# A change to a kernel

A Trainium2 kernel in Tile for eight cores. Each change is traced through the code before it is run; then its result is given, and at the end why.

## The reference

~~~python
import numpy as np
import jax
import jax.numpy as jnp
def _softmax(x, axis=-1):
    return jax.nn.softmax(x, axis=axis)
def _gelu(x):
    return jax.nn.gelu(x, approximate=True)
def _silu(x):
    return jax.nn.silu(x)
def _sigmoid(x):
    return jax.nn.sigmoid(x)
def _layernorm(x, axis=-1, eps=1e-05):
    m = jnp.mean(x, axis=axis, keepdims=True)
    v = jnp.var(x, axis=axis, keepdims=True)
    return (x - m) / jnp.sqrt(v + eps)
def _scatter_add(tgt, idx, src, axis=0):
    return tgt.at[idx].add(src)
def _segment_sum(src, seg, n):
    return jax.ops.segment_sum(src, seg, n)
kernel_name = 'mk_macaron_d1_jaxref_r4_16e6c2'
def setup_float32(seed: int=0):
    np.random.seed(seed)
    _w = jnp.asarray
    def _L0_attn_setup():
        import jax, jax.numpy as jnp
        import numpy as np
        B, T, C = (4, 1024, 256)
        H = 16
        LS = 64
        EPS = 1e-06
        def rmsnorm(x, w):
            xf = x.astype(jnp.float32)
            y = xf * jax.lax.rsqrt(jnp.mean(xf * xf, axis=-1, keepdims=True) + EPS)
            return y.astype(x.dtype) * w
        key = jax.random.key(0)
        k1, k2, k3 = jax.random.split(key, 3)
        x = jax.random.normal(k1, (B, T, C), dtype=jnp.float32)
        w_qkv = jax.random.normal(k2, (C, 3 * C), dtype=jnp.float32) * (1.0 / np.sqrt(C))
        ln_w = jnp.ones((C,), dtype=jnp.float32)
        w_proj = jax.random.normal(k3, (C, C), dtype=jnp.float32) * (1.0 / np.sqrt(C))
        return {'x': x, 'w_qkv': w_qkv, 'ln_w': ln_w, 'w_proj': w_proj}
    _L0_attn_in = _L0_attn_setup()
    def _L0_ffn_setup():
        import jax, jax.numpy as jnp
        import numpy as np
        B, S, H = (4, 512, 256)
        E, K = (8, 2)
        I_R, I_S = (4 * H, 8 * H)
        CAP_FACTOR = 1.25
        SCALE = 1.0
        key = jax.random.key(0)
        ks = jax.random.split(key, 9)
        std = 0.02
        return {'x': jax.random.normal(ks[0], (B, S, H), jnp.float32), 'router_w': std * jax.random.normal(ks[1], (E, H), jnp.float32), 'rg': std * jax.random.normal(ks[2], (E, H, I_R), jnp.float32), 'ru': std * jax.random.normal(ks[3], (E, H, I_R), jnp.float32), 'rd': std * jax.random.normal(ks[4], (E, I_R, H), jnp.float32), 'sg': std * jax.random.normal(ks[5], (H, I_S), jnp.float32), 'su': std * jax.random.normal(ks[6], (H, I_S), jnp.float32), 'sd': std * jax.random.normal(ks[7], (I_S, H), jnp.float32)}
    _L0_ffn_in = _L0_ffn_setup()
    _d = {'L0_attn_x': _L0_attn_in['x'], 'L0_attn_w_qkv': _L0_attn_in['w_qkv'], 'L0_attn_ln_w': _L0_attn_in['ln_w'], 'L0_attn_w_proj': _L0_attn_in['w_proj'], 'L0_ffn_router_w': _L0_ffn_in['router_w'], 'L0_ffn_rg': _L0_ffn_in['rg'], 'L0_ffn_ru': _L0_ffn_in['ru'], 'L0_ffn_rd': _L0_ffn_in['rd'], 'L0_ffn_sg': _L0_ffn_in['sg'], 'L0_ffn_su': _L0_ffn_in['su'], 'L0_ffn_sd': _L0_ffn_in['sd']}
    _x0 = _d['L0_attn_x']
    _d['L0_attn_x'] = jax.random.normal(jax.random.fold_in(jax.random.key(0), 1), (2, 2048, 256), dtype=_x0.dtype)
    del _x0
    return _d
def reference_float32(L0_attn_x, L0_attn_w_qkv, L0_attn_ln_w, L0_attn_w_proj, L0_ffn_router_w, L0_ffn_rg, L0_ffn_ru, L0_ffn_rd, L0_ffn_sg, L0_ffn_su, L0_ffn_sd):
    def _L0_attn_ref(x, w_qkv, ln_w, w_proj):
        import jax, jax.numpy as jnp
        import numpy as np
        B, T, C = (4, 1024, 256)
        H = 16
        LS = 64
        EPS = 1e-06
        def rmsnorm(x, w):
            xf = x.astype(jnp.float32)
            y = xf * jax.lax.rsqrt(jnp.mean(xf * xf, axis=-1, keepdims=True) + EPS)
            return y.astype(x.dtype) * w
        Bx, Tx, Cx = x.shape
        ng = Tx // LS
        hd = Cx // H
        xg = x.reshape(Bx, ng, LS, Cx)
        qkv = jnp.einsum('bglc,cd->bgld', xg, w_qkv)
        q, k, v = jnp.split(qkv, 3, axis=-1)
        q = rmsnorm(q, ln_w)
        k = rmsnorm(k, ln_w)
        q = q.reshape(Bx, ng, LS, H, hd).transpose(0, 1, 3, 2, 4)
        k = k.reshape(Bx, ng, LS, H, hd).transpose(0, 1, 3, 2, 4)
        v = v.reshape(Bx, ng, LS, H, hd).transpose(0, 1, 3, 2, 4)
        scale = 1.0 / np.sqrt(hd)
        att = jnp.einsum('bghqd,bghkd->bghqk', q, k) * scale
        causal = jnp.tril(jnp.ones((LS, LS), dtype=bool))
        att = jnp.where(causal, att, -jnp.finfo(att.dtype).max)
        att = jax.nn.softmax(att, axis=-1)
        y = jnp.einsum('bghqk,bghkd->bghqd', att, v)
        y = y.transpose(0, 1, 3, 2, 4).reshape(Bx, Tx, Cx)
        return jnp.einsum('btc,cd->btd', y, w_proj)
    def _L0_ffn_ref(x, router_w, rg, ru, rd, sg, su, sd):
        import jax, jax.numpy as jnp
        import numpy as np
        B, S, H = (4, 512, 256)
        E, K = (8, 2)
        I_R, I_S = (4 * H, 8 * H)
        CAP_FACTOR = 1.25
        SCALE = 1.0
        b, s, h = x.shape
        T = b * s
        capacity = max(int(CAP_FACTOR * T / E), 1)
        xf = x.reshape(T, h)
        eps = jnp.finfo(x.dtype).eps
        xn = xf * jax.lax.rsqrt(jnp.mean(xf * xf, axis=-1, keepdims=True) + eps)
        logits = xn @ router_w.T
        probs = jax.nn.softmax(logits, axis=-1)
        topk_p, topk_i = jax.lax.top_k(probs, K)
        rw = topk_p / jnp.sum(topk_p, axis=-1, keepdims=True)
        one_hot = jax.nn.one_hot(topk_i, E, dtype=x.dtype)
        mask = one_hot.sum(1)
        wdense = (one_hot * rw[..., None]).sum(1)
        sel = mask.T.astype(bool)
        order = jnp.argsort(~sel, axis=1, stable=True)
        dispatch = order[:, :capacity]
        count = sel.sum(axis=1)
        valid = (jnp.arange(capacity)[None, :] < count[:, None]).astype(x.dtype)
        xg = xf[dispatch]
        gate = jax.nn.silu(jnp.einsum('ech,ehi->eci', xg, rg))
        up = jnp.einsum('ech,ehi->eci', xg, ru)
        eout = jnp.einsum('eci,eih->ech', gate * up, rd)
        w = jnp.take_along_axis(wdense.T, dispatch, axis=1)
        contrib = eout * (w * valid)[..., None]
        routed = jnp.zeros_like(xf).at[dispatch.reshape(-1)].add(contrib.reshape(-1, h))
        shared = jax.nn.silu(x @ sg) * (x @ su) @ sd
        return shared + SCALE * routed.reshape(b, s, h)
    x = L0_attn_x
    x = x + 0.5 * _L0_ffn_ref(_layernorm(x, axis=-1), L0_ffn_router_w, L0_ffn_rg, L0_ffn_ru, L0_ffn_rd, L0_ffn_sg, L0_ffn_su, L0_ffn_sd)
    x = x + _L0_attn_ref(_layernorm(x, axis=-1), L0_attn_w_qkv, L0_attn_ln_w, L0_attn_w_proj)
    x = x + 0.5 * _L0_ffn_ref(_layernorm(x, axis=-1), L0_ffn_router_w, L0_ffn_rg, L0_ffn_ru, L0_ffn_rd, L0_ffn_sg, L0_ffn_su, L0_ffn_sd)
    return x
_drawn_inputs = setup_float32
def setup_float32(seed=0):
    import zlib
    import numpy as np
    out = dict(_drawn_inputs(seed))
    spreads = {'L0_attn_ln_w': (1.0, 0.2)}
    factors = {'L0_ffn_router_w': 3.758, 'L0_ffn_rg': 3.293, 'L0_ffn_ru': 3.254, 'L0_ffn_rd': 3.248}
    for name, (base, spread) in spreads.items():
        noise = np.random.default_rng([zlib.crc32(name.encode()), seed]).standard_normal(out[name].shape)
        drawn = base * np.exp(spread * noise) if base else spread * noise
        out[name] = jnp.asarray(drawn.astype(out[name].dtype))
    for name, factor in factors.items():
        out[name] = (out[name] * factor).astype(out[name].dtype)
    return out
def setup_inputs():
    return {k: jnp.asarray(v).astype(jnp.bfloat16) for k, v in setup_float32(0).items()}
def reference(**inputs):
    out = reference_float32(**{k: v.astype(jnp.float32) for k, v in inputs.items()})
    return jax.tree.map(lambda v: v.astype(jnp.bfloat16), out)
~~~

## The kernel

This version passes the check below. Parts that the changes do not touch are left out, as marked.

~~~python
import numpy as np
import ml_dtypes
import concourse.bass as bass
from concourse import mybir
F32 = mybir.dt.float32
BF = mybir.dt.bfloat16
FH = mybir.dt.float16
I32 = mybir.dt.int32
U32 = mybir.dt.uint32
ALU = mybir.AluOpType
ACTF = mybir.ActivationFunctionType
AX = mybir.AxisListType.X
GROUPS = [list(range(8))]
# ... lines 14 to 25 left out
def _constants():
# ... lines 27 to 35 left out
    before = np.zeros((128, 15, 4, 8), np.float32)
# ... lines 37 to 59 left out
    hmask = np.repeat(hm, 64, axis=1)
# ... lines 61 to 78 left out
def kernel(tc, ins, outs):
# ... lines 80 to 87 left out
    with (
        tc.sbuf_pool(name="const", bufs=1) as cp,
        tc.sbuf_pool(name="wts", bufs=1) as wp,
        tc.sbuf_pool(name="per", bufs=1) as pp,
        tc.sbuf_pool(name="work", bufs=2) as wk,
        tc.psum_pool(name="ps", bufs=2) as ps,
    ):
        pid = nc.vector.partition_id()
        xb = pp.tile([128, 4, 256], BF, name="xb")
# ... lines 97 to 99 left out
        cb = cp.tile([128, cb_np.shape[1]], BF, name="cb")
# ... lines 101 to 103 left out
        ch = cp.tile([128, ch_np.shape[1]], FH, name="ch")
# ... lines 105 to 109 left out
        beforec = cb[0:32, 416:896]
        identh = ch[:, 0:128]
        iota0 = ch[:, 128:256]
        rowid = ch[:, 256:288]
        hmaskc = ch[:, 288:800]
        scanm = cf[:, 0:32]
        iota5 = cf[:, 32:37]
        ebase = cf[:, 37:69]
        iota8 = cf[:, 69:77]
        mhalf = cf[:, 77:85]
        onesf = cf[:, 85:213]
        rw = cp.tile([8, 256], BF, name="rw")
        nc.sync.dma_start(out=rw[:], in_=ins["L0_ffn_router_w"][:, :])
        lnw = cp.tile([128, 2], BF, name="lnw")
        nc.scalar.dma_start(out=lnw[:], in_=ins["L0_attn_ln_w"].rearrange("(k p) -> p k", p=128))
        w_sg = wp.tile([128, 2, 2048], BF, name="w_sg")
        w_su = wp.tile([128, 2, 2048], BF, name="w_su")
        w_sd = wp.tile([128, 16, 256], BF, name="w_sd")
        w_rg = wp.tile([128, 2, 1024], BF, name="w_rg")
        w_ru = wp.tile([128, 2, 1024], BF, name="w_ru")
        w_rd = wp.tile([128, 8, 256], BF, name="w_rd")
        w_qkv = wp.tile([128, 2, 768], BF, name="w_qkv")
        w_pr = wp.tile([128, 2, 256], BF, name="w_pr")
        ca = cp.tile([128, ca_np.shape[1]], BF, name="ca")
        causal = ca[:, 0:512]
        basel = ca[0:96, 512:1536].rearrange("p (a c) -> p a c", a=8)
        baser = ca[:, 1536:2048].rearrange("p (t c) -> p t c", t=4)
        sg_v = ins["L0_ffn_sg"].rearrange("(k p) i -> p k i", p=128)
        su_v = ins["L0_ffn_su"].rearrange("(k p) i -> p k i", p=128)
        for c in range(2):
            s = slice(c * 1024, (c + 1) * 1024)
            nc.sync.dma_start(out=w_sg[:, :, s], in_=sg_v[:, :, s])
            nc.sync.dma_start(out=w_su[:, :, s], in_=su_v[:, :, s])
        def hold(w, src):
            nc.gpsimd.tensor_copy(w[(slice(0, 1), 0, slice(0, 1))], src)
        def load_routed(src):
            for w, n in ((w_rg, "rg"), (w_ru, "ru"), (w_rd, "rd")):
                hold(w, src)
                nc.sync.dma_start(out=w[:], in_=ins["L0_ffn_" + n][0].rearrange("(k p) i -> p k i", p=128))
        def load_rest(src):
            hold(w_sd, src)
            nc.sync.dma_start(out=w_sd[:], in_=ins["L0_ffn_sd"].rearrange("(k p) i -> p k i", p=128))
            hold(w_qkv, src)
            nc.sync.dma_start(out=w_qkv[:], in_=ins["L0_attn_w_qkv"].rearrange("(k p) i -> p k i", p=128))
            hold(w_pr, src)
            nc.sync.dma_start(out=w_pr[:], in_=ins["L0_attn_w_proj"].rearrange("(k p) i -> p k i", p=128))
            nc.gpsimd.tensor_copy(ca[0:1, 0:1], src)
            nc.sync.dma_start(out=ca[:], in_=ca_d[:, :])
        rwT = cp.tile([128, 2, 8], BF, name="rwT")
        for k in range(2):
            tp = ps.tile([128, 8], BF, name="tp", tag="tp")
            nc.tensor.transpose(tp[:], rw[:, k * 128 : (k + 1) * 128], ident[0:8, 0:8])
            nc.vector.tensor_copy(rwT[:, k, :], tp[:])
        rsp = ps.tile([128, 8], F32, name="rsp", tag="tp")
        for k in range(2):
            nc.tensor.matmul(rsp[:], ones, rwT[:, k, :], start=k == 0, stop=k == 1)
        rsum = cp.tile([128, 8], F32, name="rsum")
        nc.vector.tensor_copy(rsum[:], rsp[:])
        osel = cp.tile([32, 4], BF, name="osel")
        nc.vector.tensor_copy(osel[:], oselc[:, bass.ds(pid * 4, 4)])
        before = cp.tile([32, 8, 32], BF, name="before")
        nc.vector.tensor_copy(
            before[:].rearrange("p c x -> p (c x)"), beforec[:, bass.ds((7 - pid) * 32, 256)]
        )
# ... lines 174 to 180 stand in the diff
            nc.gpsimd.memset(vbd[0:64, :, :, :, 0, 16:17], 1.0)
            nc.gpsimd.memset(vbd[64:128, :, :, :, 1, 16:17], 1.0)
            nc.vector.tensor_tensor(lnq[:], lnw[:], lnw[:], ALU.mult)
            nc.vector.tensor_scalar(lnq[:], lnq[:], 0.25, None, ALU.mult)
            for k in range(2):
                nc.vector.tensor_scalar(
                    hmask[:, k].rearrange("p h c -> p (h c)"), hmaskc, lnq[:, k : k + 1], None, ALU.mult
                )
        def powm(out_ap, in_ap, n):
            nc.gpsimd.tensor_tensor(out_ap, in_ap, mhalf[:, 0:n], ALU.pow)
        def ln_stats(xt, mv, tiles):
            for t in tiles:
                st = wk.tile([128, 6], F32, name="st", tag="st", bufs=4)
                nc.vector.bn_stats(st[:], xt[:, t, :])
                nc.vector.bn_aggr(mv[:, t, :], st[:])
        def ln_rstd(mv, rstd, t0, n):
            ve = wk.tile([128, n], F32, name="ve", tag="ve%d" % n, bufs=4)
            nc.vector.tensor_scalar(ve[:], mv[:, t0 : t0 + n, 1], EPS_LN, None, ALU.add)
            powm(rstd[:, t0 : t0 + n], ve[:], n)
        def ln_apply(xt, xln, mv, rstd, t):
            nc.vector.tensor_scalar(
                xln, xt[:, t, :], mv[:, t, 0:1], rstd[:, t : t + 1], ALU.subtract, ALU.mult
            )
        def transposed(xln, xlnT, t):
            tp = ps.tile([128, 2, 128], FH, name="tp", tag="tp")
            for k in range(2):
                nc.tensor.transpose(tp[:, k, :], xln[:, t, k * 128 : (k + 1) * 128], identh)
            nc.scalar.copy(xlnT[:, :, t * 128 : (t + 1) * 128], tp[:])
        def glu(w_g, w_u, k_it, rhsT, n, hT):
            for it in range(k_it):
                s = slice(it * 128, (it + 1) * 128)
                g = ps.tile([128, 512], F32, name="g", tag="gu", bufs=4)
                u = ps.tile([128, 512], F32, name="u", tag="gu", bufs=4)
                for k in range(2):
                    nc.tensor.matmul(g[:, :n], w_g[:, k, s], rhsT[:, k, :n], start=k == 0, stop=k == 1)
                for k in range(2):
                    nc.tensor.matmul(u[:, :n], w_u[:, k, s], rhsT[:, k, :n], start=k == 0, stop=k == 1)
# ... lines 218 to 224 stand in the diff
            with tc.collective(
                replica_groups=GROUPS, shared_outs=[rows[:, :, :]], sems=1, stream="rows"
            ) as cc:
                inc = cc.remote_dma_broadcast_einops(
                    rows[:, :, :],
                    xln[:].rearrange("p t c -> p (t c)"),
                    remote_sem=cc.sems[0],
                    repeat="R p f -> S p R f",
                )
                cc.wait_inc(cc.sems[0], inc, acquire=[rows[:, :, :]])
            with tc.high_priority():
                lp = ps.tile([128, 4, 8], F32, name="lp", tag="tp")
                for t in range(4):
                    ts = slice(t * 128, (t + 1) * 128)
                    for k in range(2):
                        src = xlnT if xraw is None else xraw
                        nc.tensor.matmul(lp[:, t, :], src[:, k, ts], rwT[:, k, :], start=k == 0, stop=k == 1)
                b48 = (128, 4, 8)
                lg = wk.tile([128, 4, 8], F32, name="lg")
                if xraw is None:
                    nc.vector.tensor_copy(lg[:], lp[:])
                else:
                    mw = wk.tile([128, 4, 8], F32, name="mw")
                    nc.vector.tensor_tensor(
                        mw[:], mv[:, :, 0:1].broadcast_to(b48), rsum[:].unsqueeze(1).broadcast_to(b48), ALU.mult
                    )
                    nc.vector.tensor_tensor(lg[:], lp[:], mw[:], ALU.subtract)
                mx = pp.tile([128, 4, 8], F32, name="mx", tag="mx")
                mi = wk.tile([128, 4, 8], U32, name="mi")
                for t in range(4):
                    nc.vector.max(mx[:, t, :], lg[:, t, :])
                    nc.vector.max_index(mi[:, t, :], mx[:, t, :], lg[:, t, :])
                is01 = pp.tile([128, 2, 4, 8], F32, name="is01", tag="is01")
                b248 = (128, 2, 4, 8)
                nc.vector.tensor_tensor(
                    is01[:],
                    iota8.unsqueeze(1).unsqueeze(2).broadcast_to(b248),
                    mi[:, :, 0:2].rearrange("p t s -> p s t").unsqueeze(3).broadcast_to(b248),
                    ALU.is_equal,
                )
                sel = wk.tile([128, 4, 8], BF, name="sel")
                nc.vector.tensor_tensor(sel[:], is01[:, 0], is01[:, 1], ALU.add)
                sT = ps.tile([32, 128], F32, name="sT", tag="tp")
                nc.tensor.matmul(sT[:], sel[:].rearrange("p t e -> p (t e)"), ident, start=True, stop=True)
                selT = pp.tile([32, 128], BF, name="selT", tag="selT")
                nc.vector.tensor_copy(selT[:], sT[:])
                selA = pp.tile([32, 8, 128], BF, name="selA", tag="selA")
                with tc.collective(replica_groups=GROUPS, shared_outs=[selA[:]], sems=1, stream="sel") as cc:
                    inc = cc.remote_dma_broadcast_einops(
                        selA[:], selT[:], remote_sem=cc.sems[0], repeat="R p f -> S p R f"
                    )
                    cc.wait_inc(cc.sems[0], inc, acquire=[selA[:]])
                if layer == 0:
                    load_routed(selA[0:1, 7, 0:1])
                op = ps.tile([128, 8, 4], F32, name="op", tag="tp")
                for c in range(8):
                    nc.tensor.matmul(op[:, c, :], selA[:, c, :], osel[:], start=True, stop=True)
                own = wk.tile([128, 32], BF, name="own")
                nc.vector.tensor_copy(own[:], op[:].rearrange("p c t -> p (c t)"))
                pp2 = ps.tile([128, 2, 32], F32, name="pp2", tag="tp")
                nc.tensor.matmul(pp2[:, 0, :], ones, own[:], start=True, stop=True)
                nc.tensor.matmul(pp2[:, 1, :], tri2, own[:], start=True, stop=True)
                scn = wk.tile([128, 32], F32, name="scn")
                nc.vector.tensor_tensor_scan(scn[:], scanm, pp2[:, 0, :], 0.0, ALU.mult, ALU.add)
                val = wk.tile([128, 32], I32, name="val")
                nc.vector.scalar_tensor_tensor(val[:], scn[:], 4095.0, pp2[:, 1, :], ALU.add, ALU.add)
                lo_i = wk.tile([128, 32], I32, name="lo_i")
                nc.vector.tensor_scalar(lo_i[:], val[:], 127, None, ALU.bitwise_and)
                lo = wk.tile([128, 32], FH, name="lo")
# ... lines 294 to 296 left out
                hoh = wk.tile([128, 5, 32], FH, name="hoh")
# ... lines 298 to 304 left out
                rh = wk.tile([128, 5, 32], FH, name="rh")
                nc.vector.tensor_tensor(rh[:], hoh[:], rowid.unsqueeze(1).broadcast_to(b532), ALU.mult)
                lp2 = ps.tile([128, 5], F32, name="lp2", tag="tp")
                for jb in range(4):
                    oh = wk.tile([128, 128, 8], FH, name="oh", tag="oh", bufs=2)
# ... lines 310 to 318 left out
                lst = wk.tile([128, 5], I32, name="lst")
                nc.vector.tensor_scalar(lst[:], lp2[:], 2048.0, None, ALU.add)
                xg = wk.tile([128, 5, 256], FH, name="xg")
                rows_v = rows[:, :, :].rearrange("p c (t f) -> (p c t) f", t=4)
                for i in range(5):
                    nc.gpsimd.indirect_dma_start(
                        out=xg[:, i, :],
                        out_offset=None,
                        in_=rows_v,
                        in_offset=bass.IndirectOffsetOnAxis(ap=lst[:, i : i + 1], axis=0),
                    )
                if layer == 0:
                    load_rest(xg[0:1, 4, 0:1])
            hS = pp.tile([128, 16, 512], BF, name="hS", tag="hS")
            glu(w_sg, w_su, 16, xlnT, 512, hS)
            ms = wk.tile([128, 4], F32, name="ms")
            nc.vector.tensor_tensor(ms[:], rstd[:], rstd[:], ALU.mult)
            nc.vector.tensor_tensor(ms[:], ms[:], mv[:, :, 1], ALU.mult)
            nc.vector.tensor_scalar(ms[:], ms[:], EPS_MOE, None, ALU.add)
            r2 = wk.tile([128, 4], F32, name="r2")
            powm(r2[:], ms[:], 4)
            if xraw is not None:
                nc.vector.tensor_tensor(r2[:], r2[:], rstd[:], ALU.mult)
            dd = wk.tile([128, 4], F32, name="dd")
            nc.vector.tensor_tensor(dd[:], mx[:, :, 0], mx[:, :, 1], ALU.subtract)
            nc.vector.tensor_tensor(dd[:], dd[:], r2[:], ALU.mult)
            th = wk.tile([128, 4], F32, name="th")
            nc.scalar.activation(th[:], dd[:], ACTF.Tanh, scale=0.5)
            hw = wk.tile([128, 2, 4], F32, name="hw")
            nc.vector.tensor_scalar(hw[:, 0], th[:], 0.25, 0.25, ALU.mult, ALU.add)
            nc.vector.tensor_scalar(hw[:, 1], th[:], -0.25, 0.25, ALU.mult, ALU.add)
            cap = ps.tile([32, 128], F32, name="cap", tag="tp")
            for c in range(8):
                nc.tensor.matmul(cap[:], before[:, c, :], selA[:, c, :], start=c == 0, stop=c == 7)
            car = wk.tile([32, 1], F32, name="car")
            nc.vector.tensor_reduce(car[:], cap[:], AX, ALU.add)
            posT = wk.tile([32, 128], F32, name="posT")
            nc.vector.tensor_tensor_scan(posT[:], onesf[0:32, :], selT[:], car[:], ALU.mult, ALU.add)
            posh = wk.tile([32, 128], FH, name="posh")
            nc.vector.tensor_scalar(posh[:], posT[:], -1.0, 1000.0, ALU.add, ALU.min)
            pt2 = ps.tile([128, 32], FH, name="pt2", tag="tp")
            nc.tensor.transpose(pt2[:], posh[:], identh[0:32, 0:32])
            po = wk.tile([128, 32], I32, name="po")
            nc.vector.tensor_copy(po[:], pt2[:])
            hio = wk.tile([128, 32], I32, name="hio")
            nc.vector.tensor_scalar(hio[:], po[:], 7, None, ALU.arith_shift_right)
            r1 = wk.tile([128, 32], F32, name="r1")
            nc.vector.scalar_tensor_tensor(r1[:], hio[:], -639.0, ebase, ALU.mult, ALU.add)
            ro = wk.tile([128, 4, 8], F32, name="ro")
            nc.vector.scalar_tensor_tensor(
                ro[:].rearrange("p t e -> p (t e)"), po[:], 5.0, r1[:], ALU.mult, ALU.add
            )
            va = wk.tile([128, 4, 8], F32, name="va")
            nc.vector.tensor_scalar(va[:].rearrange("p t e -> p (t e)"), po[:], 640.0, None, ALU.is_lt)
            va2 = wk.tile([128, 2, 4, 8], F32, name="va2")
            nc.vector.tensor_tensor(va2[:], is01[:], va[:].unsqueeze(1).broadcast_to(b248), ALU.mult)
            rr = wk.tile([128, 2, 4, 8], F32, name="rr")
            nc.vector.tensor_tensor(rr[:], va2[:], ro[:].unsqueeze(1).broadcast_to(b248), ALU.mult)
            idxf = wk.tile([128, 2, 4], F32, name="idxf")
            nc.vector.tensor_reduce(idxf[:], rr[:], AX, ALU.add)
            idx = wk.tile([128, 2, 4], I32, name="idx")
            nc.vector.tensor_copy(idx[:], idxf[:])
            vs = wk.tile([128, 2, 4], F32, name="vs")
# ... lines 382 to 426 stand in the diff
                for s in range(2):
                    nc.gpsimd.indirect_dma_start(
                        out=yg[:, s, :],
                        out_offset=None,
                        in_=eo_v,
                        in_offset=bass.IndirectOffsetOnAxis(ap=idx[:, s, t : t + 1], axis=0),
                    )
                yield
                nc.vector.scalar_tensor_tensor(
                    xs[:, t, :], yg[:, 0, :], wv[:, 0, t : t + 1], xs[:, t, :], ALU.mult, ALU.add
                )
                nc.vector.scalar_tensor_tensor(
                    xnew[:, t, :], yg[:, 1, :], wv[:, 1, t : t + 1], xs[:, t, :], ALU.mult, ALU.add
# ... lines 440 to 446 stand in the diff
            ln_apply(xt, xl[:, 0, :], mv, rstd, t)
# ... lines 448 to 454 stand in the diff
            )
            yield
# ... lines 457 to 470 stand in the diff
                for k in range(2):
                    nc.tensor.matmul(
                        vp[:, g, :],
                        xT[:, k, g * 128 : (g + 1) * 128],
                        w_qkv[:, k, 512:768],
# ... lines 476 to 482 stand in the diff
                nc.scalar.copy(
                    vbd[r, vb, :, :, hp, 0:16].rearrange("p g a d -> p (g a) d"), vv[r, :, hp, :]
                )
            yield
            qkn = wk.tile([128, 512], FH, name="qkn", bufs=3)
            nc.vector.tensor_scalar(qkn[:, 0:256], qk[:, 0:256], rqk[:, 0:1], None, ALU.mult)
            nc.scalar.activation(qkn[:, 256:512], qk[:, 256:512], ACTF.Copy, scale=rqk[:, 1:2])
# ... lines 490 to 496 stand in the diff
            for k in range(2):
                nc.vector.tensor_tensor(
                    kbd[:, k],
                    qkT[:, 2 + k, :].rearrange("p (g c) -> p g c", g=2).unsqueeze(2).broadcast_to((128, 2, 8, 64)),
# ... lines 501 to 507 stand in the diff
                for g in range(2):
                    nc.tensor.matmul(
                        S[64 * g : 64 * g + 64, :],
                        qkT[:, k, 64 * g : 64 * g + 64],
                        kbd[:, k, g].rearrange("p h c -> p (h c)"),
                        start=False,
                        stop=True,
                        skip_group_check=True,
                    )
                nc.vector.tensor_reduce(
# ... lines 518 to 524 stand in the diff
            nc.tensor.matmul(
                nt[64:96, :], nmb[:].rearrange("p a h -> p (a h)"), ident, start=True, stop=True
            )
            nc.scalar.copy(baser[64:96, t, :], nt[64:96, :])
            PT = wk.tile([128, 8, 128], FH, name="PT", bufs=3)
            for k in range(2):
                ST = ps.tile([128, 4, 128], F32, name="ST", tag="gu", bufs=4)
                for a in range(4):
                    for g in range(2):
                        nc.tensor.matmul(
                            ST[:, a, 64 * g : 64 * g + 64],
                            kbd[:, k, g, 2 * a : 2 * a + 2, :].rearrange("p h c -> p (h c)"),
                            qkT[:, k, 64 * g : 64 * g + 64],
                            start=a == 0 and g == 0,
                            stop=False,
                            skip_group_check=True,
                        )
                for a in range(4):
                    nc.tensor.matmul(
                        ST[:, a, :], basel[:, 4 * k + a, :], baser[0:96, t, :], start=False, stop=True,
                        skip_group_check=True,
                    )
                nc.scalar.activation(PT[:, 4 * k : 4 * k + 4, :], ST[:], ACTF.Exp)
            yield
            yp = ps.tile([128, 8, 34], F32, name="yp", tag="acc")
            for a in range(8):
                for g in range(2):
                    nc.tensor.matmul(
                        yp[64 * g : 64 * g + 64, a, :],
                        PT[:, a, 64 * g : 64 * g + 64],
                        vbd[:, vb, g, a].rearrange("p h d -> p (h d)"),
                        start=True,
# ... lines 557 to 565 stand in the diff
            yield
            ty = ps.tile([128, 2, 128], FH, name="ty", tag="tp")
# ... lines 568 to 574 stand in the diff
                nc.tensor.matmul(op[:], yT[:, k, :], w_pr[:, k, :], start=k == 0, stop=k == 1)
            nc.vector.tensor_tensor(xnew[:, t, :], op[:], xt[:, t, :], ALU.add)
            yield
        def pipeline(gens, skew):
            live = [True] * len(gens)
            step = 0
            while any(live):
                for i, g in enumerate(gens):
                    if live[i] and step >= i * skew:
                        try:
                            next(g)
                        except StopIteration:
                            live[i] = False
                step += 1
        x1 = pp.tile([128, 4, 256], F32, name="x1")
        x2 = pp.tile([128, 4, 256], F32, name="x2")
        x3 = pp.tile([128, 4, 256], BF, name="x3")
        xln = [pp.tile([128, 4, 256], FH, name="xln%d" % i) for i in range(2)]
        xlnT = [pp.tile([128, 2, 512], FH, name="xlnT%d" % i) for i in range(2)]
        mv = [pp.tile([128, 4, 2], F32, name="mv%d" % i) for i in range(3)]
        rstd = [pp.tile([128, 4], F32, name="rstd%d" % i) for i in range(3)]
        xraw = pp.tile([128, 2, 512], BF, name="xraw")
        for t in range(4):
            tp = ps.tile([128, 2, 128], BF, name="tp", tag="tp")
            for k in range(2):
                nc.tensor.transpose(tp[:, k, :], xb[:, t, k * 128 : (k + 1) * 128], ident)
            nc.scalar.copy(xraw[:, :, t * 128 : (t + 1) * 128], tp[:])
        ln_stats(xb, mv[0], range(4))
        ln_rstd(mv[0], rstd[0], 0, 4)
        for t in range(4):
            ln_apply(xb, xln[0][:, t, :], mv[0], rstd[0], t)
        for t in range(4):
            transposed(xln[0], xlnT[0], t)
        late_setup()
        combine0 = ffn(0, xb, xln[0], xlnT[0], mv[0], rstd[0], xraw)
        def middle(t):
            yield from combine0(t, x1)
            yield from attention(t, x1, x2, mv[1], rstd[1])
            ln_stats(x2, mv[2], [t])
            ln_rstd(mv[2], rstd[2], t, 1)
# ... lines 615 to 631 stand in the diff
~~~

## The check

Each version is built for the chip and then run in the instruction-level simulator with its race detector on. The run must end, and the outputs must be finite and agree with the reference within bounds. A version can fail by a data race, a semaphore race, a deadlock, NaN or inf, wrong values, a read of memory that it has not written, or a refusal by the build. The simulator fills memory that was never written with NaN and refuses most reads of bytes that still belong to an earlier tile. Tile gives a tile its slot at its first write; tiles of one tag take their slots in the order in which the code first writes them, while other ready work may be reordered; a deadlock over slots is found when the kernel is built.

## Change 1, to the kernel above

~~~diff
--- before.py
+++ after.py
@@ -174,7 +174,7 @@
         iotaw = cp.tile([128, 128, 8], FH, name="iotaw")
         hmask = cp.tile([128, 2, 8, 64], FH, name="hmask")
         lnq = cp.tile([128, 2], F32, name="lnq")
-        vbd = pp.tile([128, 2, 2, 8, 2, 17], FH, name="vbd")
+        vbd = pp.tile([128, 4, 2, 8, 2, 17], FH, name="vbd")
         def late_setup():
             nc.gpsimd.tensor_copy(iotaw[:], iota0.unsqueeze(2).broadcast_to((128, 128, 8)))
             nc.gpsimd.memset(vbd[:], 0.0)
@@ -218,7 +218,7 @@
                 a = wk.tile([128, 512], F32, name="a", tag="silu", bufs=4)
                 nc.scalar.activation(a[:, :n], g[:, :n], ACTF.Silu)
                 nc.vector.tensor_tensor(hT[:, it, :n], u[:, :n], a[:, :n], ALU.mult)
-        def ffn(layer, xt, xln, xlnT, mv, rstd, xraw=None):
+        def ffn(layer, xt, xln, xlnT, mv, rstd, xraw=None, down_first=0):
             L = str(layer)
             rows = nc.dram_tensor("rows" + L, (128, 8, 1024), FH)
             eo = nc.dram_tensor("eo" + L, (8, 128, 1280), BF)
@@ -382,45 +382,51 @@
             nc.vector.tensor_reduce(vs[:], va2[:], AX, ALU.add)
             wv = wk.tile([128, 2, 4], F32, name="wv")
             nc.vector.tensor_tensor(wv[:], hw[:], vs[:], ALU.mult)
+            xs = pp.tile([128, 4, 256], F32, name="xs", tag="xs")
+            def down(tiles):
+                for t in tiles:
+                    dp = ps.tile([128, 256], F32, name="dp", tag="acc")
+                    for k in range(16):
+                        nc.tensor.matmul(
+                            dp[:], hS[:, k, t * 128 : (t + 1) * 128], w_sd[:, k, :], start=k == 0, stop=k == 15
+                        )
+                    nc.vector.scalar_tensor_tensor(xs[:, t, :], dp[:], 0.5, xt[:, t, :], ALU.mult, ALU.add)
+            down(range(down_first))
             eos = pp.tile([128, 5, 256], BF, name="eos", tag="eos")
-            for ch_, (i0, ni) in enumerate(((0, 3), (3, 2))):
-                n = ni * 128
-                xgT = wk.tile([128, 2, 384], FH, name="xgT", tag="xgT")
-                tp = ps.tile([128, 2, 384], FH, name="tp", tag="tp")
-                for i in range(ni):
-                    for k in range(2):
-                        nc.tensor.transpose(
-                            tp[:, k, i * 128 : (i + 1) * 128], xg[:, i0 + i, k * 128 : (k + 1) * 128], identh
-                        )
-                nc.vector.tensor_copy(xgT[:, :, :n], tp[:, :, :n])
-                hR = wk.tile([128, 8, 384], BF, name="hR", tag="hR")
-                glu(w_rg, w_ru, 8, xgT, n, hR)
-                for i in range(ni):
-                    ep = ps.tile([128, 256], F32, name="ep", tag="acc")
-                    for k in range(8):
-                        nc.tensor.matmul(
-                            ep[:], hR[:, k, i * 128 : (i + 1) * 128], w_rd[:, k, :], start=k == 0, stop=k == 7
-                        )
-                    nc.scalar.copy(eos[:, i0 + i, :], ep[:])
-                fs = slice(i0 * 256, (i0 + ni) * 256)
-                with tc.collective(
-                    replica_groups=GROUPS, shared_outs=[eo[:, :, fs]], sems=1, stream="eo"
-                ) as cc:
+            chunks = ((0, 2), (2, 2), (4, 1))
+            with tc.collective(
+                replica_groups=GROUPS, shared_outs=[eo[:, :, :]], sems=len(chunks), stream="eo"
+            ) as cc:
+                for ch_, (i0, ni) in enumerate(chunks):
+                    n = ni * 128
+                    xgT = wk.tile([128, 2, 256], FH, name="xgT", tag="xgT")
+                    tp = ps.tile([128, 2, 256], FH, name="tp", tag="tp")
+                    for i in range(ni):
+                        for k in range(2):
+                            nc.tensor.transpose(
+                                tp[:, k, i * 128 : (i + 1) * 128],
+                                xg[:, i0 + i, k * 128 : (k + 1) * 128],
+                                identh,
+                            )
+                    nc.vector.tensor_copy(xgT[:, :, :n], tp[:, :, :n])
+                    hR = wk.tile([128, 8, 256], BF, name="hR", tag="hR")
+                    glu(w_rg, w_ru, 8, xgT, n, hR)
+                    for i in range(ni):
+                        ep = ps.tile([128, 256], F32, name="ep", tag="acc")
+                        for k in range(8):
+                            nc.tensor.matmul(
+                                ep[:], hR[:, k, i * 128 : (i + 1) * 128], w_rd[:, k, :], start=k == 0, stop=k == 7
+                            )
+                        nc.scalar.copy(eos[:, i0 + i, :], ep[:])
+                    fs = slice(i0 * 256, (i0 + ni) * 256)
                     inc = cc.remote_dma_broadcast_einops(
                         eo[:, :, fs],
                         eos[:, i0 : i0 + ni, :].rearrange("p i f -> p (i f)"),
-                        remote_sem=cc.sems[0],
+                        remote_sem=cc.sems[ch_],
                         repeat="R p f -> S R p f",
                     )
-                    cc.wait_inc(cc.sems[0], inc, acquire=[eo[:, :, fs]])
-            xs = pp.tile([128, 4, 256], F32, name="xs", tag="xs")
-            for t in range(4):
-                dp = ps.tile([128, 256], F32, name="dp", tag="acc")
-                for k in range(16):
-                    nc.tensor.matmul(
-                        dp[:], hS[:, k, t * 128 : (t + 1) * 128], w_sd[:, k, :], start=k == 0, stop=k == 15
-                    )
-                nc.vector.scalar_tensor_tensor(xs[:, t, :], dp[:], 0.5, xt[:, t, :], ALU.mult, ALU.add)
+                    cc.wait_inc(cc.sems[ch_], inc, acquire=[eo[:, :, fs]])
+            down(range(down_first, 4))
             eo_v = eo[:, :, :].rearrange("e p (i f) -> (e p i) f", f=256)
             def combine(t, xnew):
                 yg = wk.tile([128, 2, 256], BF, name="yg", tag="yg", bufs=4)
@@ -440,7 +446,7 @@
                 )
             return combine
         def attention(t, xt, xnew, mv, rstd):
-            xl = wk.tile([128, 1, 256], FH, name="xl", bufs=3)
+            xl = wk.tile([128, 1, 256], FH, name="xl", bufs=4)
             ln_stats(xt, mv, [t])
             ln_rstd(mv, rstd, t, 1)
             yield
@@ -448,7 +454,7 @@
             tp = ps.tile([128, 2, 128], FH, name="tp", tag="tp")
             for k in range(2):
                 nc.tensor.transpose(tp[:, k, :], xl[:, 0, k * 128 : (k + 1) * 128], identh)
-            xT = wk.tile([128, 2, 256], FH, name="xT", bufs=3)
+            xT = wk.tile([128, 2, 256], FH, name="xT", bufs=4)
             nc.scalar.copy(
                 xT[:].rearrange("p k (g r c) -> p (k g) r c", g=2, r=2),
                 tp[:].rearrange("p k (g c) -> p (k g) c", g=2).unsqueeze(2).broadcast_to((128, 4, 2, 64)),
@@ -457,14 +463,14 @@
             qk = ps.tile([128, 512], F32, name="qk", tag="gu", bufs=4)
             for k in range(2):
                 nc.tensor.matmul(qk[:], xT[:, k, 64:192], w_qkv[:, k, 0:512], start=k == 0, stop=k == 1)
-            ssq = wk.tile([128, 2], F32, name="ssq", bufs=3)
-            sqj = wk.tile([128, 256], BF, name="sqj", bufs=3)
+            ssq = wk.tile([128, 2], F32, name="ssq", bufs=4)
+            sqj = wk.tile([128, 256], BF, name="sqj", bufs=4)
             for i in range(2):
                 nc.scalar.activation(
                     sqj[:], qk[:, i * 256 : (i + 1) * 256], ACTF.Square, accum_out=ssq[:, i : i + 1]
                 )
             nc.vector.tensor_scalar(ssq[:], ssq[:], 1.0 / 256, EPS_ATT, ALU.mult, ALU.add)
-            rqk = wk.tile([128, 2], F32, name="rqk", bufs=3)
+            rqk = wk.tile([128, 2], F32, name="rqk", bufs=4)
             powm(rqk[:], ssq[:], 2)
             vp = ps.tile([128, 2, 256], F32, name="vp", tag="acc")
             for g in range(2):
@@ -476,7 +482,7 @@
                         start=k == 0,
                         stop=k == 1,
                     )
-            vb = t % 2
+            vb = t
             vv = vp[:].rearrange("p g (a h d) -> p (g a) h d", h=2, d=16)
             for hp in range(2):
                 r = slice(64 * hp, 64 * hp + 64)
@@ -490,7 +496,7 @@
             tq = ps.tile([128, 4, 128], FH, name="tq", tag="tp")
             for i in range(4):
                 nc.tensor.transpose(tq[:, i, :], qkn[:, i * 128 : (i + 1) * 128], identh)
-            qkT = wk.tile([128, 4, 128], FH, name="qkT", bufs=3)
+            qkT = wk.tile([128, 4, 128], FH, name="qkT", bufs=4)
             nc.scalar.copy(qkT[:], tq[:])
             yield
             kbd = wk.tile([128, 2, 2, 8, 64], FH, name="kbd", bufs=3)
@@ -501,7 +507,7 @@
                     hmask[:, k].unsqueeze(1).broadcast_to((128, 2, 8, 64)),
                     ALU.mult,
                 )
-            nm = wk.tile([128, 16], F32, name="nm", bufs=3)
+            nm = wk.tile([128, 16], F32, name="nm", bufs=4)
             for k in range(2):
                 S = ps.tile([128, 512], F32, name="S", tag="gu", bufs=4)
                 nc.tensor.matmul(S[:], ident, causal, start=True, stop=False, skip_group_check=True)
@@ -518,7 +524,7 @@
                     nm[:, 8 * k : 8 * k + 8], S[:].rearrange("p (h c) -> p h c", c=64), AX, ALU.max, negate=True
                 )
             yield
-            nmb = wk.tile([128, 2, 16], BF, name="nmb", bufs=3)
+            nmb = wk.tile([128, 2, 16], BF, name="nmb", bufs=4)
             nc.vector.tensor_copy(nmb[:, 0, :], nm[:])
             nc.vector.tensor_tensor(nmb[:, 1, :], nm[:], nmb[:, 0, :], ALU.subtract)
             nt = ps.tile([128, 128], F32, name="nt", tag="tp")
@@ -557,9 +563,9 @@
                         stop=True,
                     )
             ypv = yp[:].rearrange("p a (h d) -> p (a h) d", h=2)
-            rec = wk.tile([128, 16], F32, name="rec", bufs=3)
+            rec = wk.tile([128, 16], F32, name="rec", bufs=4)
             nc.vector.reciprocal(rec[:], ypv[:, :, 16])
-            y = wk.tile([128, 16, 16], FH, name="y", bufs=3)
+            y = wk.tile([128, 16, 16], FH, name="y", bufs=4)
             nc.vector.tensor_tensor(
                 y[:], ypv[:, :, 0:16], rec[:].unsqueeze(2).broadcast_to((128, 16, 16)), ALU.mult
             )
@@ -568,7 +574,7 @@
             yf = y[:].rearrange("p h d -> p (h d)")
             for k in range(2):
                 nc.tensor.transpose(ty[:, k, :], yf[:, k * 128 : (k + 1) * 128], identh)
-            yT = wk.tile([128, 2, 128], FH, name="yT", bufs=3)
+            yT = wk.tile([128, 2, 128], FH, name="yT", bufs=4)
             nc.scalar.copy(yT[:], ty[:])
             op = ps.tile([128, 256], F32, name="op", tag="acc")
             for k in range(2):
@@ -615,17 +621,17 @@
             yield
             ln_apply(x2, xln[1][:, t, :], mv[2], rstd[2], t)
             transposed(xln[1], xlnT[1], t)
-        pipeline([middle(t) for t in range(4)], 2)
-        combine1 = ffn(1, x2, xln[1], xlnT[1], mv[2], rstd[2])
+        pipeline([middle(t) for t in range(4)], 1)
+        combine1 = ffn(1, x2, xln[1], xlnT[1], mv[2], rstd[2], down_first=2)
         every = pp.tile([128, 4, 8, 256], BF, name="every")
         ov = out.rearrange("b s c -> (b s) c").rearrange("(r t p) c -> p t r c", r=8, p=128)
-        def last(t):
-            yield from combine1(t, x3)
-            with tc.collective(replica_groups=GROUPS, shared_outs=[every[:, t]], sems=1, stream="out") as cc:
+        with tc.collective(replica_groups=GROUPS, shared_outs=[every[:]], sems=4, stream="out") as cc:
+            def last(t):
+                yield from combine1(t, x3)
                 inc = cc.remote_dma_broadcast_einops(
-                    every[:, t], x3[:, t, :], remote_sem=cc.sems[0], repeat="R p f -> S p R f"
-                )
-                cc.wait_inc(cc.sems[0], inc, acquire=[every[:, t]])
-            yield
-            nc.sync.dma_start(out=ov[:, t], in_=every[:, t])
-        pipeline([last(t) for t in range(4)], 1)
+                    every[:, t], x3[:, t, :], remote_sem=cc.sems[t], repeat="R p f -> S p R f"
+                )
+                cc.wait_inc(cc.sems[t], inc, acquire=[every[:, t]])
+                yield
+                nc.sync.dma_start(out=ov[:, t], in_=every[:, t])
+            pipeline([last(t) for t in range(4)], 1)
~~~

### Trace

1. The hunks in order:
 - `vbd` goes from [128,2,...] to [128,4,...].
 - `ffn` gains `down_first=0`.
 - `xs` and its matmul loop become `down(tiles)`. `down(range(down_first))` runs before the routed part and `down(range(down_first, 4))` after it (PSUM tag "acc").
 - Expert chunks go from (0,3),(3,2) to (0,2),(2,2),(4,1). `xgT`, `tp` and `hR` narrow from 384 to 256.
 - The two "eo" collectives become one with three semaphores and the whole `eo` as shared output.
 - `xl, xT, ssq, sqj, rqk, qkT, nm, nmb, rec, y, yT` go from 3 to 4 bufs; `qkn`, `kbd` and `PT` stay at 3.
 - `vb = t % 2` becomes `vb = t`.
 - The middle pipeline's skew goes from 2 to 1, and layer 1 gets `down_first=2`.
 - Four "out" collectives become one with `sems=4`, enclosing the pipeline.

2. `vbd`. `memset(vbd[:], 0.0)` and the ones at `vbd[0:64, :, :, :, 0, 16:17]` and `vbd[64:128, :, :, :, 1, 16:17]` use `:` on the enlarged dimension. Planes 2 and 3 therefore get zeros and ones before use. The copies write columns 0:16 at `vb` = 0..3, and the reader `vbd[:, vb, g, a]` uses the same `vb` in the same generator. Is any element unwritten? For t=3, the off-diagonal halves come from the memset and the diagonal ones from the copies, so every element read has a writer. Size per partition is 4·2·8·2·17·2 = 4352 bytes, up 2176.

3. Chunks.
 - Chunk 0 has n=256, `fs`=0:512 and `eos` rows 0,1. Chunk 1 has n=256, 512:1024 and rows 2,3. Chunk 2 has n=128, 1024:1280 and row 4.
 - All 1280 columns are covered once, and the row formula in `combine` still matches (e p i).
 - `tp` is 2·256·2 = 1024 bytes, inside a 2 KiB bank. Chunk 2 writes and reads only :128 of `tp`, `xgT` and `hR`, through `[:, :, :n]` and `hR[:, k, 0:128]`. No unwritten column is read.
 - `glu` takes `n` as before.

4. Could chunk 2 stall for slots of `xgT` or `hR` (2 each)? It takes chunk 0's slot, whose last readers are the `g`/`u` matmuls and the `ep` matmuls of chunk 0. Those precede it in the code and need "gu", which the `Silu` activation and the `nc.vector.tensor_tensor` in `glu` free, and "acc", which `nc.scalar.copy(eos[:, i0 + i, :], ep[:])` frees. No later work is needed for the release.

5. `down`. In layer 0, `range(0)` is empty, and `range(0,4)` runs after the chunks as before. In layer 1, tiles 0,1 come first and 2,3 last, so `xs[:, t]` is written for all four before `combine` reads it. The early call reads `hS` (written by `glu(w_sg, w_su, 16, ...)` above), `w_sd` (loaded in layer 0) and `xt` = `x2` (written in the middle pipeline). `xs` has one slot, and layer 0's last reader is `combine0(3)`, traced earlier. The DVE operand pair is PSUM `dp` and SBUF `xt`: one PSUM input, legal. "acc" order dp0, dp1, ep0... frees each tile by its own evacuation.

6. Skew 1. The segments of one generator are:
 - 0 gathers, 1 combine and stats, 2 `xl`/`xT`, 3 `qk`/`vp`, 4 `qkn`/`qkT`
 - 5 `kbd`/`S`, 6 `nmb`/`ST`/`PT`, 7 `yp`/`y`, 8 `ty`/`op`, 9 stats of `x2`, 10 apply and transpose.

 Step s runs generator i at segment s−i, lower i first. First trips: step 0 is gen 0 seg 0; step 1 is gen 0 seg 1, gen 1 seg 0. A middle trip, step 6, is gen 0 seg 6, gen 1 seg 5, gen 2 seg 4, gen 3 seg 3. The last, step 13, is gen 3 seg 10.

7. Is `kbd` with three slots too few for four generators? kbd0 is written at step 5 and last read by the `ST` matmuls at step 6. kbd3 is first written at step 8. At step 6 gen 0 reads kbd0 before gen 1 writes kbd1. The fourth tile needs only kbd0's release, two steps earlier. `PT` lives from segment 6 to segment 7 and `qkn` inside segment 4, so both hold likewise.

8. "gu" has 4 slots, and `qk` crosses a yield. qk2 is written at step 5. At step 6 come ST0, ST0', S1, S1', and only then does gen 2's `qkn` read qk2. Four tiles are thus opened while qk2 lives, where skew 2 opened two. Is this a cycle? Each ST is released by its Exp and each S by its `tensor_reduce`, before the next pair is needed. In code order, qk2 plus at most two others are live at once.

9. Should a slot be handed out cyclically, S1' would wait for qk2. Its readers need `rqk` (from segment 3) and a `qkn` slot; qkn0's was freed by its transposes at step 4. None of those needs S1', so they are ready work that can be scheduled ahead. No cycle under either policy. Steps 7 and 8 repeat the pattern with qk3 and nothing after it.

10. "tp" and "acc". `tp`, `tq`, `nt`, `ty`, `vp`, `yp` and `op` are each evacuated in the segment that writes them, up to the left-out lines around `nt` and `ty`, which the diff does not change. Two slots suffice. The eight banks split 2+4+2 as before.

11. Values that cross segments: `xT` 2→3, `rqk` 3→4, `qkT` 4→6, `nm` 5→6 and `y` 7→8, with four slots and four tiles each. `yg` had four already. `st` and `ve1` live inside one segment. `baser[64:96, t, :]` and `mv[1][:, t, :]` are indexed by t, so generators do not meet.

12. The eo collective. Does a wait meet another chunk's increments? Chunk c sends with `remote_sem=cc.sems[ch_]` and waits on `cc.wait_inc(cc.sems[ch_], inc, acquire=[eo[:, :, fs]])`. Each semaphore serves one send per peer and one wait, so a fast peer's chunk 1 cannot fill chunk 0's count. The Trainium skill's DMA page warns of exactly that when two DMAs in flight share one semaphore. Separate semaphores avoid it. The three `fs` ranges are disjoint, and `rows0/eo0` and `rows1/eo1` are distinct DRAM tensors.

13. Can a gather read `eo` early? `in_=eo_v` covers all of `eo`, so it depends on all three acquires. The remote source `eos[:, i0:i0+ni]` is written by the scalar copies just above. In layer 1, its overwrite follows layer 0's sends by dependency.

14. Compute is now traced inside the collective. Could its entry block a peer? Entry covers `eo`, which nothing local uses earlier. Each core's sends need its own `xg` and weights. No wait in chunk 0 needs a peer's chunk 1, so no cross-core cycle is visible. How the builder treats ordinary instructions inside a collective is not printed; nothing printed forbids it.

15. The out collective. `every[:, t]` is acquired per t on `cc.sems[t]`, then `nc.sync.dma_start(out=ov[:, t], in_=every[:, t])` follows the acquire. While t=0 is stored, peers write `every[:, 1]`: disjoint bytes in each partition. `combine1` inside reads `eo`, whose collective is closed. `x3[:, t, :]` is written by `combine1` before its send.

16. Space. Added: vbd 2176, xl 512, xT 1024, sqj 512, qkT 1024, y 512, yT 512, small tiles about 260. Removed: xgT 1024, hR 4096. The net is about 1.4 KiB; the total cannot be formed from left-out constant widths, and the growth is small.

17. Weighing. The riskiest new access is qk2 held across four newer "gu" tiles. It closes on the Exp and `tensor_reduce` releases, and on the `qkn` lines being ready independently. Second is the merged collective, closed by `cc.sems[ch_]` and disjoint `fs`, with a remainder of unseen builder behaviour. No fault was found, so the forecast is a pass.

Verdict before the run: it passes the check (chance of passing: 77 in 100).

### Result

The version passed the check.

## Why change 1 passed

A near version gave wrong values:

~~~text
AssertionError: relative error 3.585131e-01 > 2e-2
assert 0.3585130531578066 < 0.02
~~~

From that version to this one (the hunks that bear on the fault; 3 others are left out):

~~~diff
--- before.py
+++ after.py
@@ -175,5 +175,5 @@
         hmask = cp.tile([128, 2, 8, 64], FH, name="hmask")
         lnq = cp.tile([128, 2], F32, name="lnq")
-        vbd = pp.tile([128, 2, 2, 8, 2, 17], FH, name="vbd")
+        vbd = pp.tile([128, 4, 2, 8, 2, 17], FH, name="vbd")
         def late_setup():
             nc.gpsimd.tensor_copy(iotaw[:], iota0.unsqueeze(2).broadcast_to((128, 128, 8)))
@@ -477,5 +483,5 @@
                         stop=k == 1,
                     )
-            vb = t % 2
+            vb = t
             vv = vp[:].rearrange("p g (a h d) -> p (g a) h d", h=2, d=16)
             for hp in range(2):
~~~

The easiest place to break was the value buffer `vbd`. It is a `bufs=1` tile indexed by hand, so slot rotation does not protect it. Tile tracks accesses in the order written, and an early overwrite therefore gives wrong values without a race.

Each generator writes its plane in segment 3 (`nc.scalar.copy(vbd[r, vb, ...])`) and reads it in segment 7 (`vbd[:, vb, g, a]` in the `yp` matmuls). With skew 1, generator 2 writes at step 5 and generator 0 reads at step 7. Under `vb = t % 2` both use plane 0, so tile 0's attention takes tile 2's values. Tile 1 likewise takes tile 3's, written at step 6 and read at step 8.

`vb = t`, with `vbd` enlarged to four planes, removes the sharing. The memsets cover the new planes through `:`.

No hunk that bears on the fault touches `pipeline([middle(t) for t in range(4)], 1)`, so the near version has that skew too, but it keeps two planes and fails with relative error 3.585131e-01. The message names no tile, but this overwrite follows from the printed order alone.

The same `vb = t % 2` stands in the passing kernel. There skew 2 puts generator 2's write and generator 0's read both at step 7, and `pipeline` runs generator 0 first.

On a chip. No chip run of this version is shown, and a pass in the simulator leaves that open.

The trace in hindsight. The forecast was right, but the trace missed the deciding place. Step 2 checked that the planes of `vbd` are initialised and that writer and reader share `vb`, but not whether another generator writes the plane in between, step 11 left its life from segment 3 to 7 off the list, and step 17 ranked `qk2` riskiest.

Step 9: "Steps 7 and 8 repeat the pattern with qk3" is false. `qk3` is written at step 6 and its last reader runs at step 7, so step 7 alone repeats it.

Step 16: "small tiles about 260" holds only with padding. By shape ssq 8, rqk 8, nm 64, nmb 64 and rec 64 give 208 bytes; with `ssq` and `rqk` padded to 32 bytes each they give 256, for a net of 1408 bytes, about 1.4 KiB.

Step 10: "up to the left-out lines around `nt` and `ty`" is false. Those lines stand in the kernel printed above, and they show both tiles evacuated in their own segment.

Step 14 rested on unprinted builder behaviour; the pass settles it for this build and simulator.

To carry over. When a change lowers a pipeline's skew, check each hand-indexed plane of a single-buffer tile: list the step of its write and of its last read for every pair of generators that share the index.
